# A change to a kernel

A Trainium2 kernel in raw Bass. Each change is traced through the code before it is run; then its result is given, and at the end why.

## The inputs

From the reference program:

~~~python
kernel_name = 'mk_sandwich_d2_jaxref_r8_8ca83f'
~~~

The reference program's inputs, by name, type and shape:

~~~text
L0_attn_hidden_states: float32 [16, 512, 128]
L0_attn_Wq: float32 [128, 128]
L0_attn_Wk: float32 [128, 128]
L0_attn_Wv: float32 [128, 128]
L0_attn_Wb: float32 [4, 128]
L0_attn_conv_q: float32 [128, 4]
L0_attn_conv_k: float32 [128, 4]
L0_attn_conv_v: float32 [128, 4]
L0_attn_fir_s: float32 [4, 32, 3]
L0_attn_fir_m: float32 [4, 32, 15]
L0_attn_fir_l: float32 [4, 32, 63]
L0_attn_gate_w: float32 [4, 5, 128]
L0_attn_gate_b: float32 [4, 5]
L0_attn_log_temp: float32 [4, 1]
L0_attn_eps_param: float32 [4, 1]
L0_attn_norm_w: float32 [32]
L0_attn_Wo: float32 [128, 128]
L0_ffn_g1: float32 [128]
L0_ffn_be1: float32 [128]
L0_ffn_mix_w: float32 [128, 128]
L0_ffn_mix_b: float32 [128]
L0_ffn_g2: float32 [128]
L0_ffn_be2: float32 [128]
L0_ffn_router_w: float32 [128, 8]
L0_ffn_w1: float32 [8, 128, 512]
L0_ffn_b1: float32 [8, 512]
L0_ffn_w2: float32 [8, 512, 128]
L0_ffn_b2: float32 [8, 128]
L1_attn_gamma: float32 [128]
L1_attn_wq: float32 [128, 128]
L1_attn_wk: float32 [128, 128]
L1_attn_wv: float32 [128, 128]
L1_attn_wa: float32 [128, 128]
L1_attn_wg: float32 [128, 128]
L1_attn_wo: float32 [128, 128]
L1_ffn_W1: float32 [128, 512]
L1_ffn_b1: float32 [512]
L1_ffn_quantum_phases: float32 [512]
L1_ffn_quantum_weights_real: float32 [512]
L1_ffn_quantum_weights_imag: float32 [512]
L1_ffn_W2: float32 [512, 128]
L1_ffn_b2: float32 [128]
~~~

## The kernel

This version passes the check below. Parts that the changes do not touch are left out, as marked.

~~~python
import concourse.bass as bass
from concourse import mybir
from contextlib import ExitStack
FP32 = mybir.dt.float32
ALU = mybir.AluOpType
ACT = mybir.ActivationFunctionType
AX = mybir.AxisListType
BATCH, SEQ, D = 16, 512, 128
P = 128
TPS = SEQ // P
NT = BATCH * TPS
H, DH = 4, 32
CH = 32
CPT = P // CH
CPS = SEQ // CH
# ... lines 16 to 23 left out
class Chain:
    def __init__(self, eng, sem, turn=0, per_turn=0, start=0, waits=None):
        self.sem_of_waits = waits
        self.eng, self.sem, self.base, self.per_turn, self.n = eng, sem, turn * per_turn, per_turn, start
    def __call__(self, ins):
        self.n += 1
        ins.then_inc(self.sem, 1)
        self.eng.wait_ge(self.sem, self.base + self.n)
    def apart(self, ins):
        self(ins)
        self.eng.sem_inc(self.sem_of_waits, 1)
    def end(self):
        assert self.n == self.per_turn, (self.n, self.per_turn)
def wait_apart(eng, sem, value, waits):
    eng.wait_ge(sem, value)
    eng.sem_inc(waits, 1)
def tensors(nc, ctx, tag):
    ctx.callback(nc.all_engine_barrier)
    def sb(name, shape, dt=FP32):
        return ctx.enter_context(nc.sbuf_tensor(f"{tag}_{name}", shape, dt))
    def pb(name, shape, dt=FP32):
        return ctx.enter_context(nc.psum_tensor(f"{tag}_{name}", shape, dt))
    def sem(name):
        held = ctx.enter_context(nc.semaphore(f"{tag}_{name}"))
        ctx.callback(nc.gpsimd.sem_clear, held)
        return held
# ... lines 50 to 52 left out
def flat(ap):
    return ap.rearrange("p t d -> p (t d)")
def nth(i, u, n, of, side=2):
    return i * (side * of) + (side * n + u + 1)
def one(ap):
    return ap.rearrange("p a n -> p (a n)")
# ... lines 59 to 62 left out
        ins = dve.tensor_scalar(dst[t], src[t], mv[:, t, 0:1], rstd[:, t:t + 1], ALU.subtract, ALU.mult)
# ... lines 64 to 76 left out
        ins = dve.bn_stats(st[:, t, :], x[:, t, :])
# ... lines 78 to 82 left out
def delta_inputs(nc, x, w, scr, res):
    with ExitStack() as ctx:
        sb, pb, sem = tensors(nc, ctx, "di")
        two = lambda name, shape: [sb(f"{name}{u}", shape) for u in range(2)]
# ... lines 87 to 103 left out
        kt, kb, vt, vb = (two(n, [P, TPS, D]) for n in ("kt", "kb", "vt", "vb"))
        kq = two("kq", [D, 2, SEQ])
        beta = two("beta", [P, TPS * H])
        am, at = two("am", [P, H, TPS, CH]), two("at", [P, H, TPS, CH])
        A = [pb(f"A{u}", [P, 4, 512]) for u in range(2)]
        loaded, consts, x_first, x_rest, x_in, stored, zst, lt, own = (
            sem(n) for n in ("loaded", "consts", "x_first", "x_rest", "x_in", "stored", "zst", "lt", "own"))
# ... lines 111 to 117 left out
        pool_waits, dve_waits, pe_waits = sem("pool_waits"), sem("dve_waits"), sem("pe_waits")
        block = ctx.enter_context(nc.Block())
        X, ident = res["x"], res["ident"]
        PAIRS = BATCH // 2
# ... lines 122 to 125 left out
        def _(sp):
            sp.dma_start(X[:, 0:2 * TPS, :], x[0:2, :, :].rearrange("b (t p) d -> p (b t) d", p=P)).then_inc(x_first, 16)
            sp.dma_start(X[:, 2 * TPS:, :], x[2:, :, :].rearrange("b (t p) d -> p (b t) d", p=P)).then_inc(x_rest, 16)
            sp.wait_ge(consts, 1)
            sp.dma_start(scr["xs"].rearrange("(p a) d -> p a d", p=P), zrow[:, :].unsqueeze(1).to_broadcast([P, NTL + DEEP, D])).then_inc(zst, 16)
            for b in range(BATCH):
                sp.dma_start(scr["v"][b, 0:WIN, :], zrow[0:WIN, :]).then_inc(zst, 16)
            sp.wait_ge(x_first, 16)
            sp.sem_inc(x_in, 1)
            sp.wait_ge(x_rest, 16)
            sp.sem_inc(x_in, PAIRS - 1)
            with sp.Fori(0, PAIRS) as i:
                rows = lambda name, u: scr[name][bass.ds(2 * i + u, 1), :, :].rearrange("a p n -> (a p) n")
                for u in range(2):
                    sp.wait_ge(v_ready, nth(i, u, 0, 1))
                    sp.dma_start(scr["v"][bass.ds(2 * i + u, 1), WIN:WIN + SEQ, :].rearrange("a (t p) d -> p (a t) d", p=P), vt[u][:, :, :]).then_inc(stored, 16)
                for name, src, ready, n, of in (("vb", vb, vb_ready, 0, 1), ("k", kt, tok_ready, 0, 1), ("kb", kb, kb_ready, 0, 1)):
                    for u in range(2):
                        sp.wait_ge(ready, nth(i, u, n, of))
                        sp.dma_start(rows(name, u), flat(src[u][:, :, :])).then_inc(stored, 16)
                for u in range(2):
                    sp.wait_ge(act_ready, nth(i, u, 0, 3))
                    sp.dma_start(rows("qT", u), kq[u][:, 1, :]).then_inc(stored, 16)
                for u in range(2):
                    for name, src, ready in (("attnT", at, at_ready), ("A", am, am_ready)):
                        sp.wait_ge(ready, nth(i, u, 0, 1) + (2 if ready is at_ready else 0))
                        sp.dma_start(rows(name, u), src[u][:, :, :, :].rearrange("p h t c -> p (h t c)")).then_inc(stored, 16)
            sp.wait_ge(stored, 16 * STORES * (PAIRS + 1))
            sp.wait_ge(zst, 16 * (BATCH + 1))
        @block.gpsimd
        def _(pool):
            const = Chain(pool, consts)
# ... lines 158 to 176 left out
            def pair(i, more):
# ... lines 178 to 182 left out
                pool.wait_ge(stored, (i + 1) * (16 * STORES))
                for u in range(2):
                    pool.wait_ge(v_ready, nth(i, u, 0, 1))
                    pool.tensor_tensor(heads(vb[u][:, :, :]), heads(vt[u][:, :, :]), over(beta[u][:, :], DH), ALU.mult).then_inc(vb_ready, 1)
                for u in range(2):
                    pool.wait_ge(tok_ready, nth(i, u, 0, 1))
                    pool.tensor_tensor(heads(kb[u][:, :, :]), heads(kt[u][:, :, :]), over(beta[u][:, :], DH), ALU.mult).then_inc(kb_ready, 1)
# ... lines 190 to 201 left out
        def _(dve):
            K = 3 * (TAPS - 2)
            rows = lambda i, u: [one(X[:, bass.ds((2 * i + u) * TPS + t, 1), :]) for t in range(TPS)]
            def sums(i):
                link = Chain(dve, ln_own, i, 2, waits=dve_waits)
# ... lines 207 to 212 left out
            def pair(i, more):
                link = Chain(dve, own, i, K, waits=dve_waits)
# ... lines 215 to 238 left out
                dve.wait_ge(stored, (i + 1) * (16 * STORES))
                for u in range(2):
                    dve.wait_ge(rn_ready, nth(i, u, 0, 1))
                    dve.tensor_tensor(heads(kt[u][:, :, :]), per_head(A[u][:, 2, :]), over(rn[u][:, :], DH), ALU.mult).then_inc(tok_ready, 1)
                if more:
                    norm(i + 1)
                for u in range(2):
                    dve.wait_ge(gram_done, nth(i, u, 0, 1))
                    for dst, n, mask, ready in ((am, 0, lower, masked), (at, 1, upper, at_ready)):
                        m = mask[:, :].unsqueeze(1).unsqueeze(1).to_broadcast([P, H, TPS, CH])
                        src = A[u][:, :, 0:2 * TPS * CH].rearrange("p h (t n c) -> p h t n c", t=TPS, n=2)[:, :, :, n, :]
                        dve.tensor_tensor(dst[u][:, :, :, :], src, m, ALU.mult).then_inc(ready, 1)
                link.end()
            dve.wait_ge(loaded, 16 * 8)
            dve.wait_ge(consts, CONSTS)
            dve.wait_ge(x_in, 1)
            dve.sem_inc(at_ready, 2)
# ... lines 256 to 261 left out
        def _(act_e):
            for dst, src in ((wq, "wqT"), (wk, "wkT"), (wv, "wvT"), (wg, "gatesT")):
                act_e.dma_start(dst[:, :], w[src]).then_inc(loaded, 16)
# ... lines 265 to 268 left out
            act_e.sem_inc(stored, 16 * STORES)
            act_e.wait_ge(loaded, 16 * 8)
            act_e.activation(res["inv_temp"][:, :], log_temp[:, :], ACT.Exp, scale=-1.0).then_inc(lt, 1)
            def rows_by_channel(i):
                for u in range(2):
                    act_e.wait_ge(xT_done, nth(i, u, 0, 1))
                    act_e.activation(xnT[u][:, :], A[u][:, 0, :], ACT.Copy).then_inc(xnT_ready, 1)
            def pair(i, more):
                for n in range(3):
                    for u in range(2):
                        act_e.wait_ge(proj_done, nth(i, u, n, 3))
                        act_e.activation(conv[n][u][:, :], A[u][:, 1 + n, :], ACT.Copy, scale=taps[:, n, TAPS - 1:TAPS]).then_inc(tap_done, 1)
                act_e.wait_ge(stored, (i + 1) * (16 * STORES))
# ... lines 282 to 285 left out
                for n, dst in enumerate(([kq[u][:, 1, :] for u in range(2)], [kact[u][:, :] for u in range(2)], [vact[u][:, :] for u in range(2)])):
                    for u in range(2):
                        act_e.wait_ge(conv_ready, nth(i, u, n, 3))
                        act_e.activation(dst[u], conv[n][u][:, :], ACT.Silu).then_inc(act_ready, 1)
                    if n < 2:
                        for u in range(2):
                            act_e.wait_ge(act_ready, nth(i, u, n, 3))
                            act_e.activation(sq[n][u][:, :], dst[u], ACT.Square).then_inc(sq_ready, 1)
                for u in range(2):
                    act_e.wait_ge(tok_done, nth(i, u, 1, 2))
                    act_e.activation(flat(vt[u][:, :, :]), A[u][:, 3, :], ACT.Copy).then_inc(v_ready, 1)
                for u in range(2):
                    act_e.wait_ge(back_done, nth(i, u, 0, 1))
                    act_e.activation(kq[u][:, 0, :], A[u][:, 2, :], ACT.Copy).then_inc(back_ready, 1)
# ... lines 300 to 306 left out
        def _(pe):
            pe.wait_ge(loaded, 16 * 8)
            pe.wait_ge(consts, CONSTS)
# ... lines 310 to 315 left out
            def pair(i, more):
# ... lines 317 to 326 left out
                for n, src in enumerate((kact, vact)):
# ... lines 328 to 332 left out
                    if n == 0:
                        for u in range(2):
                            pe.wait_ge(sq_ready, nth(i, u, 1, 2))
                            for m in range(2):
                                for t in range(TPS):
                                    at_ = (m * TPS + t) * H
                                    ins = pe.matmul(A[u][:, 1, at_:at_ + H], sq[m][u][:, t * P:(t + 1) * P], head_of[:, :], start=True, stop=True)
# ... lines 340 to 347 left out
                for u in range(2):
                    wait_apart(pe, v_ready, nth(i, u, 0, 1), pe_waits)
                    if more:
                        wait_apart(pe, xnT_ready, nth(i + 1, u, 0, 1), pe_waits)
                    wait_apart(pe, back_ready, nth(i, u, 0, 1), pe_waits)
                    for t in range(TPS):
                        for c in range(CPT):
                            cols = slice(t * P + c * CH, t * P + (c + 1) * CH)
                            for h in range(H):
                                rows = slice(DH * h, DH * h + DH)
                                ins = pe.matmul(A[u][CH * c:CH * c + CH, h, t * 2 * CH:(t + 1) * 2 * CH],
                                                kq[u][rows, 0, cols], kq[u][rows, :, cols], start=True, stop=True)
# ... lines 360 to 364 left out
def fir_and_inverses(nc, w, scr, res):
    with ExitStack() as ctx:
        sb, pb, sem = tensors(nc, ctx, "fi")
# ... lines 368 to 382 left out
        am = {e: sb(f"am_{e}", [P, CH, CH]) for e in ("pool", "dve")}
        um = {e: sb(f"um_{e}", [P, CH, CH]) for e in ("pool", "dve")}
        pr = {e: sb(f"pr_{e}", [P, CH * CH // 4 + CH]) for e in ("pool", "dve")}
# ... lines 386 to 394 left out
        pool_waits, dve_waits, pe_waits = sem("pool_waits"), sem("dve_waits"), sem("pe_waits")
# ... lines 396 to 400 left out
        def _(sp):
            for b in range(BATCH):
                sp.dma_start(vwin[:, b, :, :], bass.AP(tensor=scr["v"].tensor, offset=b * (SEQ + WIN) * D,
# ... lines 404 to 411 left out
            sp.dma_start(scr["ofir"].rearrange("b (j t) d -> (b j) t d", t=WIN), oc[:, :, :]).then_inc(oc_out, 16)
            sp.wait_ge(oc_out, 16)
        def matrices(eng, e, g):
            for b in range(GP):
                for c in range(CPT):
                    src = scr["A"][bass.ds(g * GP + b, 1), c * CH:(c + 1) * CH, :].rearrange("a i (x j) -> (a x) i j", j=CH)
                    p0 = b * 64 + c * 16
                    eng.dma_start(am[e][p0:p0 + 16, :, :], src).then_inc(mats_in[e], 16)
        def solve(eng, e, chain, turn, g):
            A_, U, R = am[e], um[e], pr[e]
            eng.sem_inc(pool_waits if e == "pool" else dve_waits, 1)
            chain.apart(eng.memset(U[:, :, :], 0.0))
            chain(eng.memset(U[:, :, :].rearrange("p a b -> p (a b)")[:, 0:CH * CH:CH + 1], 1.0))
            eng.wait_ge(mats_in[e], (turn + 1) * (16 * GP * CPT))
            for j in range(CH - 1):
                n, m = j + 1, CH - 1 - j
# ... lines 428 to 431 left out
                if j < CH - 2:
                    chain(ins)
            ins.then_inc(solved[e], 1)
        SOLVE = 2 + 2 * (CH - 1) - 1
        @block.gpsimd
        def _(pool):
            with pool.Fori(0, POOL_GROUPS) as g:
                matrices(pool, "pool", g)
                chain = Chain(pool, pown, g, SOLVE, waits=pool_waits)
# ... lines 441 to 443 left out
                pool.dma_start(scr["T"][bass.ds(g, 1), :, :].rearrange("a p n -> (a p) n"),
# ... lines 445 to 447 left out
        def _(dve):
            SOFT = 9
            link = Chain(dve, own, 0, SOFT)
# ... lines 451 to 456 left out
            dve.tensor_tensor(L4, L4, over(mx[:, :], NGATE), ALU.subtract).then_inc(sub, 1)
# ... lines 458 to 478 left out
            for u in range(2):
                dve.sem_inc(fir_read, 1)
            with dve.Fori(0, H) as h:
                with dve.Fori(0, DH // GC // 2) as k:
                    for u in range(2):
                        grp = h * (DH // GC) + k * 2 + u
# ... lines 485 to 496 left out
            with dve.Fori(0, groups - POOL_GROUPS) as g:
                chain = Chain(dve, down, g, SOLVE, waits=dve_waits)
# ... lines 499 to 503 left out
        def _(act_e):
# ... lines 505 to 507 left out
            act_e.dma_start(scr["probs"].rearrange("(t p) g -> p t g", p=P), PR[:, :, :]).then_inc(pw_out, 16)
            act_e.wait_ge(pw_out, 16)
            act_e.dma_start(pw[:, :, :], scr["probs"].rearrange("(w t) g -> w t g", t=WIN)).then_inc(pw_in, 16)
            act_e.wait_ge(win_in, 16 * BATCH)
            vw = vwin[:, :, :, :].rearrange("p b j d -> p (b j) d")
            with act_e.Fori(0, D // GC // 2) as i:
                for u in range(2):
                    act_e.wait_ge(fir_done, 2 * i + u + 1)
                    act_e.activation(vst[u][:, :, :], vw[:, :, bass.ds((2 * i + u) * GC, GC)].rearrange("p w c -> p c w"), ACT.Copy)\
                         .then_inc(vst_ready, 1)
            with act_e.Fori(0, groups - POOL_GROUPS) as g:
                matrices(act_e, "dve", g + POOL_GROUPS)
                act_e.wait_ge(solved["dve"], g + 1)
                act_e.dma_start(scr["T"][bass.ds(g + POOL_GROUPS, 1), :, :].rearrange("a p n -> (a p) n"),
                                um["dve"][:, :, :].rearrange("p a b -> p (a b)")).then_inc(mats_out["dve"], 16)
                act_e.wait_ge(mats_out["dve"], (g + 1) * 16)
        @block.tensor
        def _(pe):
            for u in range(2):
                pe.sem_inc(fir_done, 1)
            with pe.Fori(0, D // GC // 2) as i:
                for u in range(2):
                    pe.wait_ge(vst_ready, 2 * i + u + 1)
                    pe.wait_ge(toep_in[u], 16 * (i + 1))
                    pe.wait_ge(fir_read, 2 * i + u + 1)
                    for c in range(GC):
                        ins = pe.matmul(F[u][:, c // 2, (c % 2) * F3 * WIN:(c % 2 + 1) * F3 * WIN], vst[u][:, c, :],
                                        toep[u][:, c * F3:(c + 1) * F3, :], start=True, stop=True)
                    ins.then_inc(fir_done, 1)
def delta_rule(nc, scr, res):
    with ExitStack() as ctx:
        sb, pb, sem = tensors(nc, ctx, "dr")
# ... lines 540 to 551 stand in the diff
        PAIRS, PB = 2, GB // 2
# ... lines 553 to 616 stand in the diff
                cols = slice(n * CH, (n + 1) * CH)
                o = O[t % 2]
                for k in range(PAIRS):
# ... lines 620 to 626 stand in the diff
                for b in range(GB):
                    pe.matmul(o[r, b, :], qT[m][b][:, cols], S[:, b, :], start=(b == 0), stop=False, skip_group_check=True)
# ... lines 629 to 660 stand in the diff
            with dve.Fori(0, TURNS // 2) as j:
                for m in range(2):
                    g = 2 * j + m
                    dve.memset(S[:, :, :], 0.0).then_inc(state_zero, 1)
                    for n in range(CPS):
                        t, c = n // CPT, n % CPT
# ... lines 667 to 675 stand in the diff
                                              ALU.mult).then_inc(s_ready, 1)
# ... lines 677 to 706 stand in the diff
    U = 4
    with ExitStack() as ctx:
        sb, pb, sem = tensors(nc, ctx, "ao")
        each = lambda name, shape: [sb(f"{name}{u}", shape) for u in range(U)]
        wo, mix, rw = sb("wo", [D, D]), sb("mix", [D, D]), sb("rw", [D, NE])
        cols = sb("cols", [D, 5])
        mix_b = sb("mix_b", [P, D])
        mhalf = sb("mhalf", [P, TPS * H])
        of, dl, vt = ([each(f"{n}{m}", [P, TPS, D]) for m in range(2)] for n in ("of", "dl", "vt"))
        o, t1, sq, h0, h1, c1 = (each(n, [P, TPS, D]) for n in ("o", "t1", "sq", "h0", "h1", "c1"))
        ss, rs = each("ss", [P, TPS * H]), each("rs", [P, TPS * H])
        st, mv, rstd, rstd2 = each("st", [P, TPS, 6]), each("mv", [P, TPS, 2]), each("rstd", [P, TPS]), each("rstd2", [P, TPS])
        xT = each("xT", [D, SEQ])
        tp, pr = ([pb(f"{n}{u}", [P, 512]) for u in range(U)] for n in ("tp", "pr"))
        rp = pr
        consts, loaded, wo_ready, mix_ready, stored, own, pown = (sem(n) for n in ("consts", "loaded", "wo_ready", "mix_ready", "stored", "own", "pown"))
        paths_in = [sem("paths_in0"), sem("paths_in1")]
        paths_used, gated, sum_ready, sq_ready, sums_ready, eps_added, r_ready, rows_ready, tp_done, xT_ready, pr_done, rp_done, x2_ready, x_added, bias_added = (
            sem(n) for n in ("paths_used", "gated", "sum_ready", "sq_ready", "sums_ready", "eps_added", "r_ready", "rows_ready", "tp_done", "xT_ready",
                             "pr_done", "rp_done", "x2_ready", "x_added", "bias_added"))
        pool_waits, dve_waits = sem("pool_waits"), sem("dve_waits")
        block = ctx.enter_context(nc.Block())
        X, PR, ident = res["x"], res["probs"], res["ident"]
        CONST = 16 * 5
        GROUPS = BATCH // U
        PATHS = 16 * 3 * U
        NORMS = 5
        def gate(b, k):
            g = PR[:, bass.ds(b * TPS, TPS), :].rearrange("p t (h g) -> p (t h) g", h=H)[:, :, k:k + 1]
            return g.to_broadcast([P, TPS * H, DH])
        @block.sync
        def _(sp):
            for dst, name in ((wo, "woT"), (mix, "mix_w"), (rw, "router_w"), (cols, "ao_cols")):
                sp.dma_start(dst[:, :], w[name]).then_inc(loaded, 16)
            sp.dma_start(mix_b[:, :], w["mix_b"].partition_broadcast(P)).then_inc(loaded, 16)
            with sp.Fori(0, GROUPS // 2) as j:
                for m in range(2):
                    sp.wait_ge(paths_used, U * (2 * j + m) + U)
                    for u in range(U):
                        bb = bass.ds(U * (2 * j + m) + u, 1)
                        sp.dma_start(of[m][u][:, :, :], scr["ofir"][bb, :, :].rearrange("a (t p) d -> p (a t) d", p=P)).then_inc(paths_in[m], 16)
                        sp.dma_start(flat(dl[m][u][:, :, :]), scr["o"][bb, :, :].rearrange("a p n -> (a p) n")).then_inc(paths_in[m], 16)
                        sp.dma_start(vt[m][u][:, :, :], scr["v"][bb, WIN:WIN + SEQ, :].rearrange("a (t p) d -> p (a t) d", p=P)).then_inc(paths_in[m], 16)
        @block.gpsimd
        def _(pool):
            pool.memset(mhalf[:, :], -0.5).then_inc(consts, 1)
            pool.wait_ge(consts, 1)
            with pool.Fori(0, GROUPS // 2) as j:
                for m in range(2):
# ... lines 756 to 762 left out
                    for n in range(NORMS):
                        for u in range(U):
                            src, dst, k, scale, eps = (ss[u][:, :], rs[u][:, :], TPS * H, 1.0 / DH, 1e-5) if n == 0 else (mv[u][:, :, 1], rstd[u][:, :], TPS, 1.0, 1e-5)
                            if n == 2:
                                dst, scale, eps = rstd2[u][:, :], 1.0 + 1e-5, 1e-10
                            if n != 3:
                                wait_apart(pool, sums_ready, nth(i, u, n - (n > 3), NORMS - 1, U), pool_waits)
                            pool.tensor_scalar(dst, src, scale, eps, ALU.mult, ALU.add).then_inc(eps_added, 1)
                            pool.wait_ge(eps_added, nth(i, u, n, NORMS, U))
                            pool.tensor_tensor(dst, dst, mhalf[:, 0:k], ALU.pow).then_inc(r_ready, 1)
        @block.vector
        def _(dve):
            dve.wait_ge(loaded, CONST)
            dve.tensor_scalar(wo[:, :], wo[:, :], cols[:, 0:1], None, ALU.mult).then_inc(wo_ready, 1)
            dve.tensor_tensor(mix[:, :], mix[:, :], ident[:, :], ALU.add).then_inc(mix_ready, 1)
            dve.sem_inc(paths_used, 2 * U)
            dve.sem_inc(sum_ready, U)
            dve.sem_inc(stored, 16 * U)
            K = 5 + 3 * U + 2
            with dve.Fori(0, GROUPS // 2) as j:
                for m in range(2):
                    i = 2 * j + m
                    link = Chain(dve, own, i, K, waits=dve_waits)
                    rows_x = lambda u: [one(X[:, bass.ds((U * i + u) * TPS + t, 1), :]) for t in range(TPS)]
# ... lines 787 to 802 left out
                    for u in range(U):
                        dve.wait_ge(r_ready, nth(i, u, 0, NORMS, U))
                        dve.tensor_tensor(heads(o[u][:, :, :]), heads(o[u][:, :, :]), over(rs[u][:, :], DH), ALU.mult).then_inc(rows_ready, 1)
                    dve.sem_inc(paths_used, U)
# ... lines 807 to 816 left out
                    dve.wait_ge(stored, 16 * U * (i + 1))
# ... lines 818 to 832 left out
                    rows_2 = lambda u: [one(res["x2"][:, bass.ds((U * i + u) * TPS + t, 1), :]) for t in range(TPS)]
# ... lines 834 to 843 left out
        def _(act_e):
            act_e.wait_ge(loaded, CONST)
            with act_e.Fori(0, GROUPS) as i:
                for u in range(U):
                    act_e.wait_ge(sum_ready, nth(i, u, 0, 1, U) + U)
                    act_e.activation(flat(sq[u][:, :, :]), flat(o[u][:, :, :]), ACT.Square).then_inc(sq_ready, 1)
                for n in range(3):
                    for u in range(U):
                        act_e.wait_ge(tp_done, nth(i, u, n, 3, U))
                        if n == 0:
                            act_e.activation(xT[u][:, :], tp[u][:, :], ACT.Copy).then_inc(xT_ready, 1)
                        else:
                            g = 2 * n - 1
                            act_e.activation(xT[u][:, :], tp[u][:, :], ACT.Identity, bias=cols[:, g + 1:g + 2], scale=cols[:, g:g + 1]).then_inc(xT_ready, 1)
                for u in range(U):
                    act_e.dma_start(scr["c1"][bass.ds(U * i + u, 1), :, :].rearrange("a p n -> (a p) n"), flat(c1[u][:, :, :])).then_inc(stored, 16)
            act_e.wait_ge(stored, 16 * U * (GROUPS + 1))
        @block.tensor
        def _(pe):
# ... lines 863 to 865 left out
            with pe.Fori(0, GROUPS) as i:
                for n, (src, rhs, dst) in enumerate(((o, wo, pr), (c1, mix, pr), (c1, rw, rp))):
# ... lines 868 to 873 left out
                    for u in range(U):
                        pe.wait_ge(xT_ready, nth(i, u, n, 3, U))
                        for t in range(TPS):
                            ins = pe.matmul(dst[u][:, t * m:(t + 1) * m], xT[u][:, t * P:(t + 1) * P], rhs[:, :], start=True, stop=True)
# ... lines 878 to 885 left out
def route(nc, w, scr, res):
    with ExitStack() as ctx:
        sb, pb, sem = tensors(nc, ctx, "rt")
# ... lines 889 to 894 left out
        ones, before = sb("ones", [P, P]), sb("before", [P, P])
        tiles, ends, starts = (sb(n, [P, NE]) for n in ("tiles", "ends", "starts"))
# ... lines 897 to 901 left out
        consts, own, sub, exps, counted, ranked, slots_ready = (sem(n) for n in ("consts", "own", "sub", "exps", "counted", "ranked", "slots_ready"))
# ... lines 903 to 906 left out
        def _(sp):
            for u in range(2):
                sp.sem_inc(freed, 1)
            with sp.Fori(0, BATCH // 2) as i:
                for u in range(2):
                    sp.wait_ge(freed, 2 * i + u + 1)
                    sp.dma_start(flat(rows[u][:, :, :]), scr["c1"][bass.ds(2 * i + u, 1), :, :].rearrange("a p n -> (a p) n")).then_inc(rows_in[u], 16)
        @block.gpsimd
        def _(pool):
            const = Chain(pool, consts)
            const(pool.memset(ones[:, :], 1.0))
            const(pool.memset(before[:, :], 1.0))
            const(pool.affine_select(out=before[:, :], in_=before[:, :], compare_op=ALU.is_gt, fill=0.0, base=0, pattern=[[1, P]], channel_multiplier=-1))
            const(pool.iota(ioti[:, :], pattern=[[1, NTL]], base=0, channel_multiplier=0))
            pool.wait_ge(slots_ready, 1)
            def send(b, u, m):
# ... lines 923 to 925 left out
                for k in range(TOPK):
                    for t in range(TPS):
                        pool.indirect_dma_start(out=scr["xs"], out_offset=bass.IndirectOffsetOnAxis(ap=sl[u][:, k, t:t + 1], axis=0),
                                                in_=rows[u][:, t, :], in_offset=None).then_inc(sent[u], 16)
            send(0, 0, 0)
            with pool.Fori(0, BATCH // 2 - 1) as i:
                for s in range(2):
                    send(2 * i + 1 + s, 1 - s, i + s)
                    pool.wait_ge(sent[s], (i + 1) * (16 * TOPK * TPS))
                    pool.sem_inc(freed, 1)
# ... lines 936 to 939 left out
        def _(dve):
            dve.wait_ge(consts, 4)
            link = Chain(dve, own)
# ... lines 943 to 946 left out
            dve.tensor_tensor(E[:, :, :], R[:, :, :], ov(m1), ALU.subtract).then_inc(sub, 1)
# ... lines 948 to 969 left out
            link(dve.tensor_tensor(starts[:, :], ends[:, :], tiles[:, :], ALU.subtract))
            link(dve.tensor_scalar(starts[:, :], starts[:, :], float(P), None, ALU.mult))
            link(dve.tensor_tensor(pos[:, :, :], cum[:, :, :], tot[:, :, :], ALU.subtract))
# ... lines 973 to 992 left out
def experts(nc, w, scr, res):
    with ExitStack() as ctx:
        sb, pb, sem = tensors(nc, ctx, "ex")
# ... lines 996 to 998 left out
        cols = sb("cols", [D, 5])
# ... lines 1000 to 1013 left out
        def _(sp):
# ... lines 1015 to 1018 left out
            for dst, name in ((b1, "b1"), (b2, "b2")):
                sp.dma_start(dst[:, :, :], w[name].partition_broadcast(P)).then_inc(loaded, 16)
            sp.dma_start(w1[:, :, :], w["w1"].rearrange("e d f -> d e f")).then_inc(loaded, 16)
            sp.dma_start(cols[:, :], w["ao_cols"]).then_inc(loaded, 16)
# ... lines 1023 to 1038 left out
        def _(dve):
# ... lines 1040 to 1047 left out
            for u in range(2):
                dve.sem_inc(out_done[u], 16)
# ... lines 1050 to 1060 left out
        def _(act_e):
            act_e.wait_ge(loaded, 80)
            def affine(j, u):
                act_e.wait_ge(xt_done, j + 3)
                act_e.activation(xT[u][:, :], x_ps[u][:, 0:P], ACT.Identity, bias=cols[:, 4:5], scale=cols[:, 3:4]).then_inc(xT_ready, 1)
# ... lines 1066 to 1079 left out
        def _(pe):
            pe.wait_ge(loaded, 80)
            for u in range(2):
                pe.sem_inc(xt_done, 1)
                pe.sem_inc(y_done, 1)
# ... lines 1085 to 1118 left out
def gate_loop(nc, w, scr, res):
    with ExitStack() as ctx:
        sb, pb, sem = tensors(nc, ctx, "gl")
        two = lambda name, shape, dt=FP32: [sb(f"{name}{u}", shape, dt) for u in range(2)]
        names = ("wq", "wk", "wv", "wa", "wg", "wo")
        W = {n: sb(n, [D, D]) for n in names}
# ... lines 1125 to 1132 left out
        loaded, consts, own, sums_ready, eps_added, r_ready, h_ready, tp_done, xT_ready, proj_done, k_ready, a_ready, sg_ready, y_ready, o_done, g_ready = (
            sem(n) for n in ("loaded", "consts", "own", "sums_ready", "eps_added", "r_ready", "h_ready", "tp_done", "xT_ready", "proj_done", "k_ready",
# ... lines 1135 to 1140 left out
        PAIRS = BATCH // 2
# ... lines 1142 to 1144 left out
        def _(sp):
            for n in names:
                sp.dma_start(W[n][:, :], w[f"gl_{n}"]).then_inc(loaded, 16)
            sp.dma_start(gamma[:, :], w["gamma"]).then_inc(loaded, 16)
        @block.gpsimd
        def _(pool):
            pool.memset(mhalf[:, :], -0.5).then_inc(consts, 1)
            pool.wait_ge(consts, 1)
# ... lines 1153 to 1186 left out
        def _(dve):
            dve.wait_ge(loaded, 16 * 7)
            dve.tensor_scalar(gamma[:, :], gamma[:, :], float(D) ** 0.5, None, ALU.mult).then_inc(g_ready, 1)
            dve.sem_inc(rows_used, 4)
            K = 15
            with dve.Fori(0, PAIRS // 2) as j:
                for m in range(2):
                    i = 2 * j + m
                    link = Chain(dve, own, i, K, waits=dve_waits)
# ... lines 1196 to 1205 left out
                    dve.sem_inc(rows_used, 2)
# ... lines 1207 to 1235 left out
                    def projected(u):
                        def rows_of_output():
                            dve.wait_ge(o_done, nth(i, u, 0, 1))
# ... lines 1239 to 1253 left out
        def _(act_e):
            act_e.wait_ge(g_ready, 1)
            with act_e.Fori(0, PAIRS) as i:
                for u in range(2):
                    act_e.wait_ge(tp_done, nth(i, u, 0, 1))
                    act_e.activation(xT[u][:, :], xq[u][:, :], ACT.Copy, scale=gamma[:, 0:1]).then_inc(xT_ready, 1)
                for n, dst, src, func, ready in ((0, k, kg, ACT.Copy, k_ready), (1, a, ao, ACT.Sigmoid, a_ready), (4, sg, kg, ACT.Silu, sg_ready)):
                    for u in range(2):
                        act_e.wait_ge(proj_done, nth(i, u, n, PROJ))
                        act_e.activation(dst[u][:, :], src[u][:, :], func).then_inc(ready, 1)
        @block.tensor
        def _(pe):
            pe.wait_ge(loaded, 16 * 7)
            with pe.Fori(0, PAIRS) as i:
# ... lines 1268 to 1272 left out
                for n, (name, dst) in enumerate((("wk", kg), ("wa", ao), ("wv", vv), ("wq", xq), ("wg", kg))):
                    for u in range(2):
# ... lines 1275 to 1278 left out
                        pe.matmul(dst[u][:, :], W[name][:, :], xT[u][:, :], start=True, stop=True).then_inc(proj_done, 1)
                for u in range(2):
# ... lines 1281 to 1283 left out
                    ins.then_inc(o_done, 1)
def phase_ffn(nc, w, res, out):
# ... lines 1286 to 1291 left out
    with ExitStack() as ctx:
        sb, pb, sem = tensors(nc, ctx, "pf")
# ... lines 1294 to 1303 left out
        bank = [[pb(f"bank{m}{u}", [P, SEQ]) for u in range(U)] for m in range(2)]
        tp = op = bank[0]
        loaded, consts, coef, trig, done, halfpi, own, sums_ready, eps_added, r_ready, h_ready, tp_done, xT_ready = (
            sem(n) for n in ("loaded", "consts", "coef", "trig", "done", "halfpi", "own", "sums_ready", "eps_added", "r_ready", "h_ready", "tp_done", "xT_ready"))
        hp_done, hid_ready, near_ready, frac, sine_ready, sum_ready, relu_ready, o_done, o_ready, x_ready, out_done = (
            sem(n) for n in ("hp_done", "hid_ready", "near_ready", "frac", "sine_ready", "sum_ready", "relu_ready", "o_done", "o_ready", "x_ready", "out_done"))
# ... lines 1310 to 1324 left out
        def _(pool):
            pool.memset(mhalf[:, :], -0.5).then_inc(consts, 1)
            pool.wait_ge(consts, 1)
            pool.sem_inc(x_ready, U)
# ... lines 1329 to 1443 left out
def build(nc, w, out):
    scr = {name: nc.dram_tensor(f"scratch_{name}", shape, FP32, kind="Internal").ap() for name, shape in (
# ... lines 1446 to 1450 left out
        def sb(name, shape):
            return ctx.enter_context(nc.sbuf_tensor(name, shape, FP32))
# ... lines 1453 to 1497 left out
~~~

## The check

Each version is built for the chip and then run in the instruction-level simulator with its race detector on. The run must end, and the outputs must be finite and agree with the reference within bounds. A version can fail by a data race, a semaphore race, a deadlock, NaN or inf, wrong values, a read of memory that it has not written, or a refusal by the build. The simulator fills memory that was never written with NaN and refuses most reads of bytes that still belong to an earlier tile.

## Change 1, to the kernel above

~~~diff
--- before.py
+++ after.py
@@ -540,12 +540,11 @@
         GB = 4
         TURNS = BATCH // GB
         X2 = TPS * H
-        tT = [sb(f"tT{b}", [P, X2, P]) for b in range(GB)]
-        aT = [sb(f"aT{b}", [P, X2, P]) for b in range(GB)]
-        kb, vb = ([sb(f"{n}{b}", [P, TPS, D]) for b in range(GB)] for n in ("kb", "vb"))
-        kk = [[sb(f"kk{m}{b}", [P, TPS, D]) for b in range(GB)] for m in range(2)]
-        qT, wT = ([[sb(f"{n}{m}{b}", [D, SEQ]) for b in range(GB)] for m in range(2)] for n in ("qT", "wT"))
-        us = [sb(f"us{m}", [P, GB, TPS, D]) for m in range(2)]
+        sets = lambda name, shape: [[sb(f"{name}{m}{b}", shape) for b in range(GB)] for m in range(2)]
+        tT, aT = sets("tT", [P, X2, CH]), sets("aT", [P, X2, CH])
+        kk, kb, vb = (sets(n, [P, TPS, D]) for n in ("kk", "kb", "vb"))
+        qT, wT = sets("qT", [D, SEQ]), sets("wT", [D, SEQ])
+        us = sb("us", [P, GB, TPS, D])
         oo = [sb(f"oo{m}", [P, GB, D]) for m in range(2)]
         S = sb("S", [D, GB, D])
         diag = sb("diag", [D, D])
@@ -553,64 +552,57 @@
         W, SP_ = ([pb(f"{n}{k}", [P, 512]) for k in range(PAIRS)] for n in ("W", "SP"))
         O = [pb(f"O{m}", [P, GB, D]) for m in range(2)]
         UW = [pb(f"UW{m}", [P, TPS, D]) for m in range(2)]
-        consts, loads_t, loads_a, zeroed, u_done, u_ready, state_zero = (
-            sem(n) for n in ("consts", "loads_t", "loads_a", "zeroed", "u_done", "u_ready", "state_zero"))
-        loads_kq = [sem("loads_kq0"), sem("loads_kq1")]
+        consts, w_done, w_ready, state_zero, pe_waits = (sem(n) for n in ("consts", "w_done", "w_ready", "state_zero", "pe_waits"))
+        loads = [sem("loads0"), sem("loads1")]
         ws_done, ua_ready, s_done, s_ready, o_done, o_ready = (
             sem(n) for n in ("ws_done", "ua_ready", "s_done", "s_ready", "o_done", "o_ready"))
         stored = [sem("stored0"), sem("stored1")]
         block = ctx.enter_context(nc.Block())
         NS = CPS * PAIRS
-        UWS = 2 * GB
-        FIRST = 6
+        LOADS = 16 * GB * (CPT + 5)
         @block.sync
         def _(sp):
-            sp.wait_ge(zeroed, 2 * GB)
             with sp.Fori(0, TURNS // 2) as j:
                 for m in range(2):
                     g = 2 * j + m
                     one = lambda name, b: scr[name][bass.ds(g * GB + b, 1), :, :].rearrange("a p n -> (a p) n")
-                    sp.wait_ge(u_done, UWS * g + UWS)
+                    sp.wait_ge(o_done, TPS * g + 1)
                     for b in range(GB):
                         for c in range(CPT):
                             r = slice(c * CH, (c + 1) * CH)
                             tsrc = scr["T"][bass.ds(g * (GB // 2) + b // 2, 1), (b % 2) * 64 + c * 16:(b % 2) * 64 + c * 16 + 16, :]
-                            sp.dma_start(tT[b][r, :, r], tsrc.rearrange("a x (j i) -> j (a x) i", i=CH)).then_inc(loads_t, 16)
-                        for name, dst in (("kb", kb), ("vb", vb)):
-                            sp.dma_start(flat(dst[b][:, :, :]), one(name, b)).then_inc(loads_t, 16)
-                    for b in range(GB):
-                        sp.dma_start(flat(kk[m][b][:, :, :]), one("k", b)).then_inc(loads_kq[m], 16)
-                        sp.dma_start(qT[m][b][:, :], one("qT", b)).then_inc(loads_kq[m], 16)
-                    sp.wait_ge(o_done, TPS * g + TPS)
-                    for b in range(GB):
-                        for c in range(CPT):
-                            r = slice(c * CH, (c + 1) * CH)
-                            sp.dma_start(aT[b][r, :, r], scr["attnT"][bass.ds(g * GB + b, 1), r, :].rearrange("a j (x i) -> (a j) x i", i=CH)).then_inc(loads_a, 16)
+                            sp.dma_start(tT[m][b][r, :, :], tsrc.rearrange("a x (j i) -> j (a x) i", i=CH)).then_inc(loads[m], 16)
+                        for name, dst in (("kb", kb), ("vb", vb), ("k", kk), ("qT", qT), ("attnT", aT)):
+                            to = dst[m][b]
+                            sp.dma_start(to[:, :] if dst is qT else flat(to[:, :, :]), one(name, b)).then_inc(loads[m], 16)
         @block.gpsimd
         def _(pool):
-            const, clear = Chain(pool, consts), Chain(pool, zeroed)
-            for b in range(GB):
-                clear(pool.memset(tT[b][:, :, :], 0.0))
-                clear(pool.memset(aT[b][:, :, :], 0.0))
+            const = Chain(pool, consts)
             const(pool.memset(diag[:, :], 0.0))
             for h in range(H):
                 r = slice(h * DH, (h + 1) * DH)
                 const(pool.memset(diag[r, r], 1.0))
         @block.tensor
         def _(pe):
-            pe.sem_inc(u_done, UWS)
-            pe.sem_inc(o_done, TPS)
-            def part(g, n):
-                b, w_ = n // 2, n % 2
-                pe.wait_ge(u_ready, UWS * g + n + 1)
-                for h in range(H):
-                    hd = slice(h * DH, (h + 1) * DH)
-                    for t in range(TPS):
-                        if w_:
-                            ins = pe.matmul(UW[1][hd, t, :], kb[b][:, t, hd], tT[b][:, h * TPS + t, :], start=True, stop=True)
-                        else:
-                            ins = pe.matmul(UW[0][:, t, hd], tT[b][:, h * TPS + t, :], vb[b][:, t, hd], start=True, stop=True)
-                ins.then_inc(u_done, 1)
+            pe.sem_inc(o_done, TPS + 1)
+            def w_tile(g, m, b, t):
+                if t == 0:
+                    wait_apart(pe, w_ready, GB * g + b + 1, pe_waits)
+                for c in range(CPT):
+                    r = slice(c * CH, (c + 1) * CH)
+                    for h in range(H):
+                        hd = slice(h * DH, (h + 1) * DH)
+                        ins = pe.matmul(UW[b % 2][hd, t, r], kb[m][b][r, t, hd], tT[m][b][r, h * TPS + t, :], start=True, stop=True)
+                if t == TPS - 1:
+                    ins.then_inc(w_done, 1)
+            def u_chunk(m, n):
+                t, c = n // CPT, n % CPT
+                r = slice(c * CH, (c + 1) * CH)
+                for b in range(GB):
+                    for h in range(H):
+                        at_ = (b % PB) * D + h * DH
+                        pe.matmul(W[b // PB][r, at_:at_ + DH], tT[m][b][r, h * TPS + t, :], vb[m][b][r, t, h * DH:(h + 1) * DH],
+                                  start=(b % PB == 0 and h == 0), stop=False, skip_group_check=True)
             def chunk(g, m, n):
                 t, c = n // CPT, n % CPT
                 r = slice(c * CH, (c + 1) * CH)
@@ -620,7 +612,7 @@
                     if n:
                         pe.wait_ge(s_ready, g * NS + (n - 1) * PAIRS + k + 1)
                     for b in range(PB * k, PB * (k + 1)):
-                        ins = pe.matmul(W[k][r, (b % PB) * D:(b % PB + 1) * D], wT[m][b][:, cols], S[:, b, :], start=True, stop=True)
+                        ins = pe.matmul(W[k][r, (b % PB) * D:(b % PB + 1) * D], wT[m][b][:, cols], S[:, b, :], start=False, stop=True, skip_group_check=True)
                     ins.then_inc(ws_done, 1)
                 if c == 0:
                     pe.wait_ge(o_ready, TPS * g + t + 1)
@@ -629,32 +621,34 @@
                 for k in range(PAIRS):
                     pe.wait_ge(ua_ready, g * NS + n * PAIRS + k + 1)
                     for b in range(PB * k, PB * (k + 1)):
-                        ins = pe.matmul(SP_[k][:, (b % PB) * D:(b % PB + 1) * D], kk[m][b][r, t, :], us[m][r, b, t, :], start=(n == 0 and b % PB == 0),
+                        ins = pe.matmul(SP_[k][:, (b % PB) * D:(b % PB + 1) * D], kk[m][b][r, t, :], us[r, b, t, :], start=(n == 0 and b % PB == 0),
                                         stop=False, skip_group_check=True)
                     ins.then_inc(s_done, 1)
+                for b in range(GB):
+                    for h in range(H):
+                        hd = slice(h * DH, (h + 1) * DH)
+                        ins = pe.matmul(o[r, b, hd], aT[m][b][r, h * TPS + t, :], us[r, b, t, hd], start=False, stop=True, skip_group_check=True)
                 if c == CPT - 1:
-                    if t == 0:
-                        pe.wait_ge(loads_a, (g + 1) * (16 * GB * CPT))
-                    for b in range(GB):
-                        for h in range(H):
-                            ins = pe.matmul(o[:, b, h * DH:(h + 1) * DH], aT[b][:, h * TPS + t, :], us[m][:, b, t, h * DH:(h + 1) * DH],
-                                            start=False, stop=True, skip_group_check=True)
                     ins.then_inc(o_done, 1)
+                if n < CPS - 1:
+                    u_chunk(m, n + 1)
             with pe.Fori(0, TURNS // 2) as j:
-                pe.wait_ge(loads_t, (2 * j + 1) * (16 * GB * (CPT + 2)))
-                for n in range(UWS):
-                    part(2 * j, n)
+                for b in range(GB):
+                    for t in range(TPS):
+                        if b == t == 0:
+                            wait_apart(pe, loads[0], LOADS * (j + 1), pe_waits)
+                        w_tile(2 * j, 0, b, t)
                 for m in range(2):
                     g = 2 * j + m
-                    pe.wait_ge(u_ready, UWS * (g + 1) + 2)
-                    pe.wait_ge(loads_kq[m], (j + 1) * (16 * GB * 2))
+                    u_chunk(m, 0)
+                    pe.wait_ge(w_ready, GB * (g + 1) + 2)
                     pe.wait_ge(state_zero, g + 1)
                     for n in range(CPS):
                         chunk(g, m, n)
-                        if m == 0 and FIRST <= n < FIRST + UWS:
-                            if n == FIRST:
-                                pe.wait_ge(loads_t, (2 * j + 2) * (16 * GB * (CPT + 2)))
-                            part(g + 1, n - FIRST)
+                        if m == 0:
+                            if n == 0:
+                                wait_apart(pe, loads[1], LOADS * (j + 1), pe_waits)
+                            w_tile(g + 1, 1, n // TPS, n % TPS)
         @block.vector
         def _(dve):
             dve.wait_ge(consts, 1 + H)
@@ -667,9 +661,8 @@
                         r = slice(c * CH, (c + 1) * CH)
                         two = lambda ap: ap.rearrange("p (b d) -> p b d", b=PB)
                         for k in range(PAIRS):
-                            u = us[m][r, PB * k:PB * (k + 1), t, :]
                             dve.wait_ge(ws_done, g * NS + n * PAIRS + k + 1)
-                            dve.tensor_tensor(u, u, two(W[k][r, 0:PB * D]), ALU.subtract).then_inc(ua_ready, 1)
+                            dve.tensor_copy(us[r, PB * k:PB * (k + 1), t, :], two(W[k][r, 0:PB * D])).then_inc(ua_ready, 1)
                         for k in range(PAIRS):
                             dve.wait_ge(s_done, g * NS + n * PAIRS + k + 1)
                             dve.tensor_tensor(S[:, PB * k:PB * (k + 1), :], two(SP_[k][:, 0:PB * D]), diag[:, :].unsqueeze(1).to_broadcast([D, PB, D]),
@@ -677,30 +670,27 @@
                     dve.wait_ge(s_ready, (g + 1) * NS)
         @block.scalar
         def _(act_e):
-            act_e.sem_inc(u_ready, 2)
+            act_e.sem_inc(w_ready, 2)
             act_e.sem_inc(o_ready, 2)
             for m in range(2):
                 act_e.sem_inc(stored[m], 16 * GB)
-            def part(g, m, n):
-                b, w_ = n // 2, n % 2
-                act_e.wait_ge(u_done, UWS * (g + 1) + n + 1)
-                act_e.activation(wT[m][b][:, :] if w_ else flat(us[m][:, b, :, :]), flat(UW[w_][:, :, :]), ACT.Copy).then_inc(u_ready, 1)
+            def w_out(g, m, b):
+                act_e.wait_ge(w_done, GB * g + b + 1)
+                act_e.activation(wT[m][b][:, :], flat(UW[b % 2][:, :, :]), ACT.Copy, scale=-1.0).then_inc(w_ready, 1)
             with act_e.Fori(0, TURNS // 2) as j:
-                for n in range(UWS):
-                    part(2 * j, 0, n)
+                for b in range(GB):
+                    w_out(2 * j, 0, b)
                 for m in range(2):
                     g = 2 * j + m
-                    for n in range(CPS):
-                        t = n // CPT
-                        if n % CPT == CPT - 1:
-                            act_e.wait_ge(stored[t % 2], (TPS // 2 * g + t // 2 + 1) * (16 * GB))
-                            act_e.wait_ge(o_done, TPS * (g + 1) + t + 1)
-                            act_e.activation(flat(oo[t % 2][:, :, :]), flat(O[t % 2][:, :, :]), ACT.Copy).then_inc(o_ready, 1)
-                            act_e.wait_ge(o_ready, TPS * g + t + 3)
-                            for b in range(GB):
-                                act_e.dma_start(scr["o"][bass.ds(g * GB + b, 1), :, t * D:(t + 1) * D].rearrange("a p n -> (a p) n"), oo[t % 2][:, b, :]).then_inc(stored[t % 2], 16)
-                        if m == 0 and FIRST <= n < FIRST + UWS:
-                            part(g + 1, 1, n - FIRST)
+                    for t in range(TPS):
+                        act_e.wait_ge(stored[t % 2], (TPS // 2 * g + t // 2 + 1) * (16 * GB))
+                        act_e.wait_ge(o_done, TPS * (g + 1) + t + 2)
+                        act_e.activation(flat(oo[t % 2][:, :, :]), flat(O[t % 2][:, :, :]), ACT.Copy).then_inc(o_ready, 1)
+                        act_e.wait_ge(o_ready, TPS * g + t + 3)
+                        for b in range(GB):
+                            act_e.dma_start(scr["o"][bass.ds(g * GB + b, 1), :, t * D:(t + 1) * D].rearrange("a p n -> (a p) n"), oo[t % 2][:, b, :]).then_inc(stored[t % 2], 16)
+                        if m == 0:
+                            w_out(g + 1, 1, t)
             for m in range(2):
                 act_e.wait_ge(stored[m], 16 * GB * (TPS // 2 * TURNS + 1))
 def attention_output(nc, w, scr, res):
~~~

### Trace

1. The diff, hunk by hunk.
   - Allocation: `tT`, `aT` shrink to `[P, 16, 32]` in two sets. `kb` and `vb` gain a second set. `us` becomes single.
   - Semaphores: `loads[m]`, `w_done`, `w_ready`, `pe_waits` replace the load, `u_*` and `zeroed` ones.
   - sync: one `o_done` wait, then all loads of a turn.
   - gpsimd: the zero memsets go.
   - tensor: `w_tile` and `u_chunk` replace `part`. `W` now accumulates, and the `aT` products run per chunk.
   - vector: a `tensor_copy` replaces the subtract.
   - scalar: `w_out` with `scale=-1.0`, and a loop over `t`.

2. Space. Per partition, `tT` and `aT` go from 32 KiB each to 16 KiB each; `kb` and `vb` rise from 8 to 16 KiB each; `us` falls from 16 to 8 KiB. The net is a fall of 24 KiB. PSUM stays at W 2, SP 2, O 2, UW 2, which is eight banks.

3. Load counts and contents. Per `b` there are CPT = 4 `tT` DMAs plus 5, so 9. Four batches give 36, and 36·16 = 576 = `LOADS`. Destinations: `tT[m][b][r, :, :]` is `[32, 16, 32]`, matching `j (a x) i`. `flat(aT)` is `[128, 512]`, matching the store `p (h t c)`, so index `h * TPS + t` is right. The removed memsets filled off-diagonal blocks that no longer exist; all 128 rows of `tT` are written by c = 0..3.

4. Are loads early enough and not too early? `pe.sem_inc(o_done, TPS + 1)` gives 5. SP waits 4g+1: g=0 needs 1, g=1 needs 5, g=2 needs 9 (turn 0 done), g=3 needs 13 (turn 1 done). The last increment of a turn sits on the last `aT` matmul of chunk 15. Everything PE reads from that set is issued before it: `w_tile`, `u_chunk` (none after n=15), `qT`, `kk`. The Trainium skill's TensorE page states that MATMULs start and complete in program order, so the reuse is safe. The `w_tile` after chunk 15 with m=0 reads set 1. For j=1, `loads[0]` cannot begin to grow past 576 until turn 0 is done, which is after PE met its 576 wait; no stray increments fill that count.

5. UW and wT handshakes. `w_ready` starts at 2. `w_tile` waits 4g+b+1, meaning 4g+b-1 outputs have been evacuated: exactly the previous user of bank `b % 2`. At g=0, b=2 it waits 3, which is `w_out` 0. `w_out` waits `w_done` 4g+b+1, and the increment is on the last matmul of t=3, so all t, all c and all h are written before `flat(UW)` is read. PE's `GB * (g + 1) + 2` is all four outputs of the turn: 6 for g=0, 10 for g=1. Rewriting `wT[m]` follows `w_done` of turn g, issued on PE after all of turn g-2. Both directions close.

6. Can ACT and PE cycle? ACT at t waits `o_done` 4(g+1)+t+2, which is initial 5 plus 4g+t+1: the end of chunk 4t+3. Then `w_out(g+1, 1, t)` needs `w_tile` b=t, issued after chunks 4t..4t+3. PE at n=8 (b=2) needs `w_out` of b=0, which ACT does after t=0, already released at n=3. PE at n=8 also needs `o_ready` 4g+3, which is O[0] after t=0. At g=1 PE waits for `w_out` b=3, after ACT's t=3; both triggers lie behind PE. At j=1 SP loads g=2 after turn 0 and PE waits for them after turn 1. No cycle.

7. Accumulation in W. `u_chunk` for (r, c) starts on `b % PB == 0 and h == 0`, clearing bits of bank k in quadrant c; the other seven blocks of that bank find clear bits and overwrite. 8 blocks of 32 cover 256 columns. The `ws` matmul with `start=False` adds over those columns. Result: T·vb plus (−W)·S, which is the old subtract. For n=0, S is zero after `state_zero`. The clear stays in quadrant c by the PSUM page's zero region.

8. Does PE write W while DVE reads it? `u_chunk(m, n+1)` comes after PE waited `ua_ready` for k=0 and k=1 of chunk n, the last DVE reads of W. Between turns, `u_chunk(m, 0)` comes after the same waits in chunk 15. Within a chunk, DVE reads W[0] while PE writes W[1], a different bank. The copy has one PSUM input and an SBUF fp32 output, which is legal.

9. Single `us`. DVE rewrites `us[r, :, t, :]` in turn g after `ws_done` of chunk n, behind all matmuls of turn g-1. The `aT` matmuls of chunk n read only rows `r` and column block `t`, just written and covered by both `ua_ready` waits. Nothing unwritten is read.

10. O. `qT` with b=0 starts quadrant c and sets bits for all 512 columns over four b. `aT` adds 32-wide blocks to `o[r, b, hd]`. `o_done` sits on the last `aT` at c=3, when all four quadrants are complete. ACT reads O[t%2] while PE moves to the other bank; `o_ready` 4g+t+1 guards the return.

11. Wait lines and names. `pe_waits` is created before `wait_apart(pe, ...)`; it is only incremented. `consts` still reaches 1+H for DVE. `zeroed`, `loads_a` and `loads_kq` have no surviving printed user in the function.

12. Row tiles. In `w_tile`, for one bank, c=0..3 are row tiles and h=0..3 are quadrants: `UW[b % 2][hd, t, r]` with operands at rows `r`. (c=0, h=0) and (c=1, h=0) hit one bank and quadrant, four matmuls apart, with no wait. The PSUM page warns that two TensorE writes from different row tiles into one bank × quadrant can collide. The gram matmuls give each row tile h its own bank, so they do not exercise this. The bytes are disjoint and every write has `start=True`, so values do not depend on overlap. `u_chunk` (row tile c) followed by the K=128 `ws` does touch the same W bytes. Whether the simulator models overlap of row tiles is not shown; in a queue-order model the results are right. This stays open as a risk of a bank conflict.

13. Operand legality. K=32 operands at partitions 0, 32, 64, 96 with outputs at 32-multiples have the same form as the gram matmuls; both operands of each product start at the same `r`. Outputs are at most 128 columns, in one bank.

14. Weighing. Counts, reuse, accumulation bits and order of engines all close. The riskiest new access is the reuse of W by `u_chunk`, closed by `pe.wait_ge(ua_ready, g * NS + n * PAIRS + k + 1)` for both k. The remaining doubt is the row-tile sharing of UW, which would show as a bank conflict. The forecast is a pass.

Verdict before the run: it passes the check (chance of passing: 71 in 100).

### Result

The version failed with a data race.

~~~text
PsumBankConflict: PSUM bank conflict (core 0): PE WRITE(dr_UW0) and the earlier PE WRITE(dr_UW0) both use PSUM bank 6, partitions 0-31, and nothing orders them: the earlier instruction is PE instruction #1649 and engine PE is only synchronized with PE instructions through #1648. PSUM collision: two Tensor Engine matmuls from different row tiles (stationary operands at SBUF partitions 0 and 32, tiling mode 32x32) write the same PSUM bank quadrant (partitions 0-31 and 0-31) without ordering. The PE array runs different row tiles of one tiling mode concurrently; on trn2 this is NRT error 1004 (PSUM_COLLISION) at 4 or more fp32 columns per matmul and silently wrong sums at 1-2 columns.
Prior Instruction I-2527 :  PE Matmult out=[dt.float32@dr_UW0_set:[[512, 32], [1, 32]]] in=[dt.float32@dr_tT00_set:[[512, 32], [1, 32]], dt.float32@dr_kb00_set:[[512, 32], [1, 32]]] start_tensor_calc=True stop_tensor_calc=True tile_size=(32, 32) tile_position=(0, 0) 
Current Instruction I-2531 :  PE Matmult out=[dt.float32@dr_UW0_set+32:[[512, 32], [1, 32]]] in=[dt.float32@dr_tT00_set+16384:[[512, 32], [1, 32]], dt.float32@dr_kb00_set+16384:[[512, 32], [1, 32]]] start_tensor_calc=True stop_tensor_calc=True tile_size=(32, 32) tile_position=(32, 0) 
~~~

## Trying a fix

Step 12 names this fault. In `w_tile`, row tiles 0 and 32 both write `dr_UW0`, bank 6, partitions 0-31, and PE is synchronized only through #1648, before #1649. Each row tile must finish before the next starts; an outer c with `w_done` waits supplies that without a ninth bank.

~~~diff
--- before.py
+++ after.py
@@ -586,14 +586,15 @@
         def _(pe):
             pe.sem_inc(o_done, TPS + 1)
-            def w_tile(g, m, b, t):
-                if t == 0:
+            def w_tile(g, m, b, c):
+                if c == 0:
                     wait_apart(pe, w_ready, GB * g + b + 1, pe_waits)
-                for c in range(CPT):
-                    r = slice(c * CH, (c + 1) * CH)
+                else:
+                    wait_apart(pe, w_done, CPT * GB * g + CPT * b + c, pe_waits)
+                r = slice(c * CH, (c + 1) * CH)
+                for t in range(TPS):
                     for h in range(H):
                         hd = slice(h * DH, (h + 1) * DH)
                         ins = pe.matmul(UW[b % 2][hd, t, r], kb[m][b][r, t, hd], tT[m][b][r, h * TPS + t, :], start=True, stop=True)
-                if t == TPS - 1:
-                    ins.then_inc(w_done, 1)
+                ins.then_inc(w_done, 1)
             def u_chunk(m, n):
                 t, c = n // CPT, n % CPT
@@ -635,8 +636,8 @@
             with pe.Fori(0, TURNS // 2) as j:
                 for b in range(GB):
-                    for t in range(TPS):
-                        if b == t == 0:
+                    for c in range(CPT):
+                        if b == c == 0:
                             wait_apart(pe, loads[0], LOADS * (j + 1), pe_waits)
-                        w_tile(2 * j, 0, b, t)
+                        w_tile(2 * j, 0, b, c)
                 for m in range(2):
                     g = 2 * j + m
@@ -649,5 +650,5 @@
                             if n == 0:
                                 wait_apart(pe, loads[1], LOADS * (j + 1), pe_waits)
-                            w_tile(g + 1, 1, n // TPS, n % TPS)
+                            w_tile(g + 1, 1, n // CPT, n % CPT)
         @block.vector
         def _(dve):
@@ -676,5 +677,5 @@
                 act_e.sem_inc(stored[m], 16 * GB)
             def w_out(g, m, b):
-                act_e.wait_ge(w_done, GB * g + b + 1)
+                act_e.wait_ge(w_done, CPT * GB * g + CPT * b + CPT)
                 act_e.activation(wT[m][b][:, :], flat(UW[b % 2][:, :, :]), ACT.Copy, scale=-1.0).then_inc(w_ready, 1)
             with act_e.Fori(0, TURNS // 2) as j:
~~~

Each `w_done` increment now ends one row tile, and the next waits for it: 16g+4b+c increments exist before tile c. ACT waits 16g+4b+4, all four tiles, and its `w_ready` orders the bank's next use. `u_chunk` and the `aT` products keep row tile c in quadrant c, so they do not share a quadrant. The remaining risk is a hidden fault where `u_chunk` and the 128-row `wT` product accumulate in W; a pass is likelier. Chance of passing: 80 in 100.

The patched version passed the check.

The pass confirms that ordering the row tiles removes the reported conflict, and the check found no second fault; it was not run on a chip. The patch cures the fault and gives up overlap between row tiles of one batch. "the next waits for it" is false where c is 0: that tile waits only for `w_ready`, which suffices because the neighbouring batch uses the other bank. In the `m == 0` interleaving, the `ua_ready` waits of the chunk between already order the tiles.

## Why change 1 failed

The PSUM page of the Trainium skill gives the rule: different row tiles of the PE array may not write one bank and quadrant at the same time, and software must order them. The former `part` used `kb[b][:, t, hd]`, all 128 rows against a zero-filled `tT`, so it had no separate row tiles. The page measures error 1004 at 4 or more fp32 columns, and these writes have 32. This kernel on a chip: not run.

The trace in hindsight. Step 12 named the exact pair and then let it go: "in a queue-order model the results are right". It took disjoint bytes to make overlap harmless, while the rule goes by bank and quadrant. The bank and quadrant shared by different row tiles and the missing wait decided the case.

Step 4's rule that MATMULs complete in program order does not cover this: row tiles run concurrently. Step 5's "Both directions close" covers only the exchange between PE and ACT, not PE against itself on UW. Step 14 ranked a conflict that the printed code already showed as "remaining doubt". The 576 of `LOADS`, the 24 KiB saved and the `o_done` waits, rechecked, hold, and the patched version keeps them.

To carry over. Where matmuls run on different row tiles, as when a K=128 matmul over zero-padded blocks is split into K=32 matmuls at different start partitions, list bank and quadrant for each row tile's output. Two row tiles of one tiling mode that write the same quadrant of one bank need between them a semaphore wait that covers the earlier tile's completion, directly or through a later matmul, or an explicit drain, even with disjoint columns.
